# A change to a kernel

A Trainium2 kernel in raw Bass. Each change is traced through the code before it is run; then its result is given, and at the end why.

## The inputs

From the reference program:

~~~python
kernel_name = 'mk_gnn_preln_d2_gnn_r8_3c738c'
~~~

The reference program's inputs, by name, type and shape:

~~~text
x: float32 [1250, 768]
src: int32 [40000]
dst: int32 [40000]
L0_gnn_W1: float32 [768, 2048]
L0_gnn_att_src1: float32 [4, 512]
L0_gnn_att_dst1: float32 [4, 512]
L0_gnn_b1: float32 [2048]
L0_gnn_W2: float32 [2048, 768]
L0_gnn_att_src2: float32 [1, 768]
L0_gnn_att_dst2: float32 [1, 768]
L0_gnn_b2: float32 [768]
L1_gnn_W1: float32 [768, 768]
L1_gnn_b1: float32 [768]
L1_gnn_W2: float32 [768, 768]
L1_gnn_b2: float32 [768]
~~~

## The kernel

This version passes the check below. Parts that the changes do not touch are left out, as marked.

~~~python
import concourse.bass as bass
from concourse import mybir
from contextlib import ExitStack
import itertools
import math
fp32 = mybir.dt.float32
f32r = mybir.dt.float32r
bf16 = mybir.dt.bfloat16
u16 = mybir.dt.uint16
i32 = mybir.dt.int32
ALU = mybir.AluOpType
ACT = mybir.ActivationFunctionType
AX = mybir.AxisListType
P = 128
# ... lines 15 to 17 left out
HEADS, HID = 4, 512
T = (N + P - 1) // P
# ... lines 20 to 22 left out
KH = HID // P
# ... lines 24 to 43 left out
NC = len(CHUNKS)
G = 2
NG = T // G
HALF = D // 2
# ... lines 48 to 66 left out
        self.nc, self.at, self.end = nc, at, end
# ... lines 68 to 70 left out
        self.at = (start + size + 31) // 32 * 32
        assert self.at <= self.end, (name, self.at, self.end)
        return self.nc.alloc_sbuf_tensor_at(name, shape, dtype, offset=start)
class Memory:
    def __init__(self, nc, keep):
# ... lines 76 to 90 left out
        self.v2 = own("v2", [P, HEADS * KH, 2], fp32)
# ... lines 92 to 103 left out
        self.rows_all = Area(nc, self.at_rows, end)("rows", [P, T, DS], fp32)
        self.rows = self.rows_all[:, :, 0:D]
# ... lines 106 to 132 left out
        mem = Memory(nc, keep)
# ... lines 134 to 155 left out
def inverse_root(nc, chain, v, root, y, tmp):
# ... lines 157 to 159 left out
    chain(nc.vector.tensor_scalar(tmp, tmp, -0.5, 1.5, ALU.mult, ALU.add))
# ... lines 161 to 168 left out
    def chain(ins, wait=True):
# ... lines 170 to 174 left out
class Weights:
# ... lines 176 to 207 left out
    def hi(self, nc, act, q, c, g):
        n = CHUNKS[c][1]
        act.wait_ge(self.pf_ready, q * NG + g + 3)
        act.wait_ge(self.used, q * NG + g + 1)
        nc.scalar.activation(self.ring[0][:, g, :, 0:n], self.pf[:, (c * NG + g) % 2, :, 0:n], ACT.Copy)\
            .then_inc(self.hi_ready, 1)
# ... lines 214 to 228 left out
def shift_parts(nc, chain, mem, scores, done, ready, tiles=slice(0, T)):
# ... lines 230 to 232 left out
    chain(nc.vector.tensor_tensor(peak, amax, scores[0][:, tiles], ALU.add))
# ... lines 234 to 242 left out
def first_layer(nc, st, mem, x, src, dst, W2, b1, as2, ad2, h_scratch, w_in, a_in, load_weights, load_vectors, tile_in, later):
# ... lines 244 to 298 left out
    W1_TILES = [(k + 1) * D // HID + ((k + 1) * D % HID > 0) for k in range(KH)]
# ... lines 300 to 335 left out
    h_ready, h_out = sem("h_ready"), sem("h_out")
# ... lines 337 to 346 left out
    mem.top = top
    junk2 = sbx("junk2", [P, D], bf16)
    rden = sbx("rden", [P, NDT], fp32)
    oT = [sbx("oT_hi", [P, KH, CW], f32r), sbx("oT_lo", [P, KH, CW], f32r)]
# ... lines 351 to 356 left out
    w2 = [sbx("w2_hi", [P, KH, DS], f32r), sbx("w2_lo", [P, KH, DS], f32r)]
# ... lines 358 to 361 left out
    second = mem.rows_all[:, :, D], al02[:, :, 0]
    second_dest = mem.rows_all[:, :, D + 1], al02[:, :, HEADS]
    def dest_scores(h):
        return al[:, :, HEADS + h], al02[:, :, HEADS + h]
    p_g = [banks[:, 0, :], banks[:, 1, :]]
    p_a = banks[:, 2:6, :].rearrange("p (t b) c -> p t b c", b=2)
    p_o = banks[:, 6, :].rearrange("p (f c) -> p f c", f=KH)
    wt = Weights(Area(nc, mem.at_weights, mem.at_x), sem, "1", banks[:, 7, :].rearrange("p (a c) -> p a c", a=2))
# ... lines 370 to 373 left out
    turned, ohi_done, olo_done, ones_done = sem("turned"), sem("ohi_done"), sem("olo_done"), sem("ones_done")
    g_ready, g_out = sem("g_ready"), sem("g_out")
    zeroed = sem("zeroed")
    a2_in, scored, v2_done = sem("a2_in"), sem("second_slopes"), sem("v2_done")
    a2_early, w2_early = sem("a2_early"), [sem(f"w2_early{k}") for k in range(KH)]
# ... lines 379 to 389 left out
    def v2_count(h, k):
        return 2 * KH * h + 2 * (k + 1 if h == 0 else (2, 3, 0, 1).index(k) + 1)
# ... lines 392 to 416 left out
    with nc.Block() as block:
        @block.sync
        def _(sp):
# ... lines 420 to 426 left out
            for n in range(FIRST):
# ... lines 428 to 438 left out
                if n == FIRST - 1:
                    sp.wait_ge(v_done, 2 * KD * HEADS)
                    for k in range(KH):
                        sp.wait_ge(wlo_done, KD * (HEADS - 1) + W1_TILES[k])
                        sp.dma_start(w2_first[:, k, :], W2v[:, k, :]).then_inc(w2_early[k], 16)
                sp.wait_ge(h_out, n + 1)
                sp.dma_start(h_scratch[ORDER[i], :, n % T, :], stage[:, n % 2, :]).then_inc(spilled[n % 2], 16)
            def load_w2(i):
                sp.dma_start(w2_st[:, i % 2, :], W2v[:, i, :]).then_inc(w2_in[i % 2], 16)
            for j in range(2):
                sp.wait_ge(spilled[j], 16 * (FIRST // 2))
            sp.wait_ge(h_ready, HEADS * T)
            load_w2(0)
            load_w2(1)
            for a, vec in enumerate((as2, ad2)):
                sp.dma_start(a2bc[:, a, :], vec.to_broadcast([P, D])).then_inc(a2_in, 16)
            def load_bias(h):
                if h >= 1:
                    sp.wait_ge(z_done, h * NC + 1)
                sp.dma_start(b1bc[:, 0:HID], b1.rearrange("(a n) -> a n", a=HEADS)[h:h + 1, :].to_broadcast([P, HID])).then_inc(b_in, 16)
            load_bias(0)
            for h in range(HEADS):
                for k in (2, 3):
                    sp.wait_ge(w2lo_done, h * KH + k - 1)
                    load_w2(h * KH + k)
                if h + 1 < HEADS:
                    for k in (2, 3):
                        sp.wait_ge(w2lo_done, h * KH + k + 1)
                        load_w2((h + 1) * KH + k)
                    for k in (0, 1):
                        sp.wait_ge(v2_done, v2_count(h + 1, k + 2))
                        load_w2((h + 1) * KH + k)
                    for t in range(T):
                        sp.wait_ge(wt.used, (h + 1) * (NC * NG) + (t // G + 1))
                        sp.dma_start(hs[:, t, 1, 0:HID].bitcast(fp32), h_scratch[h + 1, :, t, :]).then_inc(tile_in[t], 16)
                    load_bias(h + 1)
            sp.wait_ge(deg_done, 1)
            half.sync(sp)
        @block.gpsimd
        def _(pool_):
            nc.gpsimd.memset(ident[:, :], 0.0).then_inc(made, 1)
            nc.gpsimd.memset(tri[:, :], 1.0).then_inc(made, 1)
            nc.gpsimd.memset(ones[:, :].bitcast(fp32), 1.0).then_inc(made, 1)
            nc.gpsimd.memset(pick[:, :].bitcast(fp32), 0.0).then_inc(made, 1)
            for a in range(2):
                nc.gpsimd.iota(w_i[:, a, :], pattern=[[WD, NW]], base=a * (WD - 1), channel_multiplier=0).then_inc(made, 1)
            nc.gpsimd.iota(c_i[:, 0, :], pattern=[[1, EJ]], base=1, channel_multiplier=EJ).then_inc(made, 1)
            nc.gpsimd.iota(c_i[:, 1, :], pattern=[[-1, EJ]], base=NCH, channel_multiplier=-EJ).then_inc(made, 1)
            nc.gpsimd.iota(steps[:, :, :], pattern=[[1, EJ], [-1, FIX]], base=0, channel_multiplier=EJ).then_inc(made, 1)
            nc.gpsimd.iota(base[:, :, :], pattern=[[-WK, NW], [0, FIX]], base=OFFSET, channel_multiplier=0).then_inc(made, 1)
            pool_.wait_ge(made, 10)
            nc.gpsimd.affine_select(out=ident[:, :], in_=ident[:, :], compare_op=ALU.not_equal, fill=1.0,
                                    base=0, pattern=[[-1, P]], channel_multiplier=1).then_inc(made, 1)
            nc.gpsimd.affine_select(out=tri[:, :], in_=tri[:, :], compare_op=ALU.is_ge, fill=0.0,
                                    base=0, pattern=[[1, NW]], channel_multiplier=-1).then_inc(made, 1)
            for r in range(2):
                nc.gpsimd.affine_select(out=pick[:, :], in_=pick[:, :].bitcast(fp32), compare_op=ALU.not_equal,
                                        fill=1.0, base=-r * 2 * T, pattern=[[-1, 2 * T]], channel_multiplier=1).then_inc(made, 1)
                pool_.wait_ge(made, 13 + r)
            nc.gpsimd.iota(codes[:, :, :, :], pattern=[[OFFSET, 2], [0, FIX], [1, WK]], base=0, channel_multiplier=0).then_inc(made, 1)
            nc.gpsimd.iota(place[:, :], pattern=[[1, NCH]], base=0, channel_multiplier=0).then_inc(made, 1)
            pool_.wait_ge(made, 16)
            for i, (t0, t1) in enumerate(PARTS):
                pool_.wait_ge(norm_ready, i + 1)
                for t in range(t0, t1):
                    nc.gpsimd.tensor_scalar(xr[:, t, :], xr[:, t, :], rstd[:, t:t + 1], nmr[:, t:t + 1],
                                            ALU.mult, ALU.add).then_inc(h_done, 1)
            nc.gpsimd.memset(counts[:, :, HELD * WD:NP], 0).then_inc(pad_counts, 1)
            pool_.wait_ge(rows_done, 1)
            pool_.wait_ge(wlo_done, HEADS * KD)
            pool_.wait_ge(v2_done, 2 * KH)
            nc.gpsimd.memset(hs[:, :, 0, HID:HID + 2].bitcast(fp32), 1.0).then_inc(ones_done, 1)
            nc.gpsimd.memset(hs[:, :, 0, HID + 2:HA].bitcast(fp32), 0.0).then_inc(ones_done, 1)
            nc.gpsimd.memset(hs[:, :, 1, HID:HA].bitcast(fp32), 0.0).then_inc(ones_done, 1)
            pool_.wait_ge(h_ready, HEADS * T)
# ... lines 514 to 520 stand in the diff
        @block.scalar
        def _(act):
            def weight_hi(i, ks=range(KD)):
                act.wait_ge(w_in, 16 * (i + 1))
                for k in ks:
                    if i >= 1:
                        if k < KD - 1:
                            act.wait_ge(w_free, (KD - 1) * (i - 1) + k + 1)
                        else:
                            act.wait_ge(h_ready, T * i)
                    nc.scalar.activation(w[0][:, k, :], w_st[:, k, :], ACT.Copy).then_inc(whi_done, 1)
            def count_out(g):
                wd, k = GROUPS[g]
                act.wait_ge(hot_used, wd + k)
                nc.scalar.activation(counts[:, :, wd * WD:(wd + k) * WD],
                                     count_bank(g)[:, 0:k * WK].rearrange("p (d s) -> p s d", s=T), ACT.Copy).then_inc(win_out, 1)
            act.dma_start(e_i[:, 0, :, :], src.rearrange("(p j e) -> p j e", j=EJ, e=EC)).then_inc(e_in, 16)
            act.dma_start(e_i[:, 1, :, :], dst.rearrange("(p j e) -> p j e", j=EJ, e=EC)).then_inc(e_in, 16)
            def deviations(i):
                tiles = slice(*PARTS[i])
                act.wait_ge(var_done, i + 1)
                nc.scalar.activation(root[:, tiles], ve[:, tiles], ACT.Sqrt).then_inc(roots, 1)
            def turned_hi(t):
                act.wait_ge(xt_done, t + 1)
                nc.scalar.activation(xT[0][:, :, t * P:(t + 1) * P], p_x[t % 2][:, 0:KD, :], ACT.Relu).then_inc(hi_done, 1)
            def edges_float():
                act.wait_ge(e_in, 32)
                nc.scalar.activation(e_f[:, :, :, :], e_i[:, :, :, :], ACT.Copy).then_inc(ef_ready, 1)
            def edges_out(sources, dests, n, done):
                act.wait_ge(done, 1)
                nc.scalar.activation(sources, p_e[:, 0, 0:n], ACT.Copy).then_inc(edges_out_done, 1)
                nc.scalar.activation(dests, p_e[:, 1, 0:n], ACT.Copy, scale=float(T)).then_inc(edges_out_done, 1)
            edges_float()
            deviations(0)
            weight_hi(0, range(0, 3))
            turned_hi(0)
            weight_hi(0, range(3, KD))
            turned_hi(1)
            edges_out(e_src[:, :], e_dst[:, :], NCH, et_done)
            deviations(1)
            for n in range(FIRST):
                if n + 2 < T:
                    turned_hi(n + 2)
                if n == FIRST - 2:
                    act.wait_ge(v_done, 2 * KD * HEADS)
                    nc.scalar.activation(vr[0][:, :, :], vcol[:, :, :], ACT.Copy).then_inc(vhi, 1)
                if n % T == T - 1:
                    weight_hi(n // T + 1)
                if n >= 2:
                    act.wait_ge(spilled[n % 2], 16 * (n // 2))
                act.wait_ge(h_ready, n + 1)
                nc.scalar.activation(stage[:, n % 2, :], p_h[n % 2], ACT.Copy).then_inc(h_out, 1)
                if n == 3:
                    deviations(2)
                if n == 6:
                    edges_out(s_i[:, :], d_f[:, :], NW * FIX, picked)
                for g in groups_after(n):
                    count_out(g)
            def row_hi(t):
                if t == HS_FREE:
                    act.wait_ge(v2_done, 2 * KH)
                n = FIRST + t
                act.wait_ge(h_ready, n + 1)
                nc.scalar.activation(hs[:, t, 0, 0:HID], p_h[n % 2], ACT.Copy).then_inc(hhi_done, 1)
            for i, (d0, n) in enumerate(SPANS):
                act.wait_ge(rows_done, i + 1)
                nc.scalar.activation(al_row[:, d0:d0 + n], p_row[0:NV, i, 0:n], ACT.Copy).then_inc(row_out, 1)
            for t in range(T - 3):
                row_hi(t)
            def degrees_out():
                act.wait_ge(d_step, T - 1)
                act.wait_ge(w2lo_done, HEADS * KH)
                for j in range(2):
                    nc.scalar.activation(deg_f[j][:, :], deg_sum[:, j * NP // 2:(j + 1) * NP // 2], ACT.Copy).then_inc(deg_f_ready, 1)
            for j in range(2):
                act.wait_ge(spilled[j], 16 * (FIRST // 2))
            act.wait_ge(al_ready, 2)
            def split_rows(h, g):
                if h == 0:
                    return
                for t in range(g * G, (g + 1) * G):
                    act.wait_ge(tile_in[t], (1 + h) * 16)
                    nc.scalar.activation(hs[:, t, 0, 0:HID], hs[:, t, 1, 0:HID].bitcast(fp32), ACT.Copy).then_inc(hhi_done, 1)
            def split_weights(h, ks):
                act.wait_ge(g_out, h * (NC * NB) + 2)
                for k in ks:
                    i = h * KH + k
                    act.wait_ge(w2_in[i % 2], 16 * w2_loads(h, k))
                    nc.scalar.activation(w2[0][:, k, 0:D], w2_st[:, i % 2, :], ACT.Copy).then_inc(w2hi_done, 1)
            def split_slopes(h):
                act.wait_ge(v2_done, 2 * KH * (h + 1))
                nc.scalar.activation(w2[0][:, :, D:DS], mem.v2[:, h * KH:(h + 1) * KH, :], ACT.Copy).then_inc(v2hi_done, 1)
            def elu_exp(q):
                act.wait_ge(z_done, q + 2)
                for dts, m in tile_groups(q):
                    for dt in range(NDT)[dts]:
                        nc.scalar.activation(pos[0:m, dt, :], z[0:m, dt, 0:HID], ACT.Relu)
                        last = nc.scalar.activation(ev[0:m, dt, :], z[0:m, dt, 0:HID], ACT.Exp)
                last.then_inc(exp_done, 1)
            def elu_hi(q, dt):
                m = rows_of(q % NC * NDT + dt)
                act.wait_ge(turned, q * NDT + dt + 1)
                nc.scalar.activation(oT[0][:, :, dt * P:dt * P + m], p_o[:, :, 0:m], ACT.Copy, bias=-1.0).then_inc(ohi_done, 1)
            for h in range(HEADS):
                scores = al[:, :, h], al02[:, :, h]
                for c in range(NC):
                    q = h * NC + c
                    last, second_last = before(q, 1), before(q, 2)
                    for g in range(NG):
# ... lines 630 to 643 stand in the diff
                        elu_exp(last)
                    if c == 0:
                        split_rows(h, 3)
                    if c == 1:
                        split_weights(h, range(2))
                        split_slopes(h)
# ... lines 650 to 657 stand in the diff
            def second_hi(t):
                act.wait_ge(wt.used, (SECOND + 1) * NG)
                act.wait_ge(top_step, tops_until((1, 2, 3, 4, 6, 7, 7, 7, 7, 7)[t]))
                act.wait_ge(g_out, final_row(t))
                nc.scalar.activation(hs2[0][:, t, 0:D], rows[:, t, :], ACT.Copy).then_inc(hi2_done, 1)
            for t in range(2):
                second_hi(t)
            elu_exp(SECOND - 1)
            for t in range(2, 4):
                second_hi(t)
            for dt in range(NDT):
                elu_hi(SECOND - 1, dt)
            for t in range(4, T - NDT):
                second_hi(t)
            for g in range(NG):
                wt.exps(nc, act, second, SECOND, 0, g)
                if g >= 1:
                    wt.hi(nc, act, SECOND, 0, g - 1)
                if 2 <= g < 2 + NDT:
                    second_hi(T - NDT + g - 2)
            wt.hi(nc, act, SECOND, 0, NG - 1)
            half.scalar(act)
        @block.vector
        def _(dve):
            chain = chain_on(dve, s_step)
            dve.sem_inc(wt.pf_ready, 2)
            dve.sem_inc(z_done, 1)
            dve.sem_inc(g_out, 2)
            def dest_spans():
                dve.wait_ge(ef_ready, 1)
                dests = e_f[:, 1, :, :].bitcast(fp32)
                chain(nc.vector.tensor_reduce(dmm[:, 0, :], dests, AX.X, ALU.min), False)
                chain(nc.vector.tensor_reduce(dmm[:, 1, :], dests, AX.X, ALU.max))
                dve.wait_ge(made, 10)
            def chunk_windows():
                of_window = lambda a: w_i[:, a, :].unsqueeze(1).to_broadcast([EP, EJ, NW])
                of_chunk = lambda v: v.unsqueeze(2).to_broadcast([EP, EJ, NW])
                chain(nc.vector.tensor_tensor(ov[:, 0, :, :], of_window(0), of_chunk(dmm[:, 1, :]), ALU.is_le), False)
                chain(nc.vector.tensor_tensor(ov[:, 1, :, :], of_window(1), of_chunk(dmm[:, 0, :]), ALU.is_ge))
                chain(nc.vector.tensor_tensor(ov[:, 0, :, :], ov[:, 0, :, :], ov[:, 1, :, :], ALU.mult))
                for a in range(2):
                    chain(nc.vector.tensor_tensor(met[:, a, :, :], ov[:, 0, :, :], of_chunk(c_i[:, a, :]), ALU.mult), a == 1)
                for a in range(2):
                    nc.vector.tensor_reduce(cand[:, a, :], met[:, a, :, :].rearrange("p j w -> p w j"), AX.X, ALU.max).then_inc(red_ready, 1)
            def edge_keys():
                dve.wait_ge(edges_out_done, 2)
                by_row = lambda v: v.rearrange("e (p j) -> e j p", j=EJ)
                by_turn = lambda v: v.rearrange("e (j p) -> e j p", j=EJ)
                chain(nc.vector.tensor_scalar(s_hi[:, 0:NCH], e_src[:, :], 7, None, ALU.logical_shift_right), False)
                chain(nc.vector.tensor_scalar(s_lo[:, 0:NCH], e_src[:, :], P - 1, None, ALU.bitwise_and))
                chain(nc.vector.tensor_tensor(by_row(key[:, :]), by_turn(e_dst[:, :]), by_turn(s_hi[:, 0:NCH]), ALU.add), False)
                chain(nc.vector.tensor_copy(by_row(low[:, :]), by_turn(s_lo[:, 0:NCH])))
            def window_bounds():
                dve.wait_ge(et_done, 2)
                chain(nc.vector.tensor_reduce(far[:, :], p_w[:, :, :], AX.X, ALU.max))
                chain(nc.vector.tensor_scalar(wc[:, 0:1], far[:, 1:2], -1.0, float(NCH), ALU.mult, ALU.add))
                chain(nc.vector.tensor_scalar(wc[:, 0:1], wc[:, 0:1], float(NCH - FIX), None, ALU.min))
                chain(nc.vector.tensor_scalar(wc[:, 1:2], wc[:, 0:1], float(FIX), far[:, 0:1], ALU.add, ALU.max))
                nc.vector.scalar_tensor_tensor(out=wc[:, 2:3], in0=wc[:, 1:2], scalar=-float(FIX), in1=wc[:, 0:1],
                                               op0=ALU.add, op1=ALU.subtract).then_inc(wc_ready, 1)
            def spread_chunks():
                dve.wait_ge(wr_done, 1)
                chain(nc.vector.tensor_copy(rows_of_w[:, :, :], p_r[:, :, :]))
                first = rows_of_w[0:EP, 0, :].unsqueeze(2).to_broadcast([EP, NW, FIX])
                for j in range(EJ):
                    nc.vector.tensor_tensor(spread[j][:, :, :], first, steps[:, j, :].unsqueeze(1).to_broadcast([EP, NW, FIX]),
                                            ALU.is_equal).then_inc(spread_ready, 1)
                chain(nc.vector.tensor_copy(until[:, :], rows_of_w[:, 2, :]), False)
                chain(nc.vector.tensor_tensor(reach[:, :], rows_of_w[:, 1, :], rows_of_w[:, 2, :], ALU.subtract), False)
                chain(nc.vector.tensor_scalar(total[:, :], rows_of_w[0:1, 2, NW - 1:NW], 1.0, None, ALU.max), False)
            def window_parts():
# ... lines 729 to 732 left out
                chain(nc.vector.tensor_tensor(split(d_f), split(d_f), base[:, :, :], ALU.add))
                for twin in range(2):
                    chain(nc.vector.tensor_copy(parts_of[:, :, 0, :, twin], split(s_lo)), False)
                    chain(nc.vector.tensor_tensor(parts_of[:, :, 1, :, twin], split(d_f), split(s_hi), ALU.add), twin == 1)
# ... lines 737 to 740 left out
            def factors(i):
                tiles = slice(*PARTS[i])
                nc.vector.tensor_scalar(ve[:, tiles], mv[:, tiles, 1], EPS, None, ALU.add).then_inc(var_done, 1)
# ... lines 744 to 747 left out
            def turned_lo(t):
                dve.wait_ge(hi_done, t + 1)
                hi = xT[0][:, :, t * P:(t + 1) * P].bitcast(fp32)
                nc.vector.scalar_tensor_tensor(out=xT[1][:, :, t * P:(t + 1) * P], in0=p_x[t % 2][:, 0:KD, :], scalar=0.0,
                                               in1=hi, op0=ALU.max, op1=ALU.subtract).then_inc(lo_done, 1)
# ... lines 753 to 765 left out
            def extra_chunks():
# ... lines 767 to 769 left out
                with dve.Fori(0, rounds) as r:
# ... lines 771 to 775 left out
                    nc.vector.tensor_reduce(at_w1[:, :], past[:, :], AX.X, ALU.add).then_inc(x_step, 1)
# ... lines 777 to 781 left out
                    nc.vector.tensor_reduce(chunk[:, :], here[:, :], AX.X, ALU.add).then_inc(x_step, 1)
                    after(6)
                    nc.vector.tensor_tensor(chunk[:, :], chunk[:, :], round_[:, :], ALU.add).then_inc(x_step, 1)
                    after(7)
                    nc.vector.tensor_scalar(round_[:, :], round_[:, :], 1.0, None, ALU.add).then_inc(x_step, 1)
# ... lines 787 to 790 left out
                    for a, v in enumerate((own_low, own_key)):
                        nc.vector.tensor_reduce(v[:, :], of_chunk[:, a, :], AX.X, ALU.add).then_inc(x_step, 1)
                    after(12)
                    nc.vector.scalar_tensor_tensor(out=own_key[:, :], in0=at_w1[0:EC, :], scalar=-float(WK), in1=own_key[:, :],
                                                   op0=ALU.mult, op1=ALU.add).then_inc(x_step, 1)
# ... lines 796 to 801 left out
                    nc.vector.tensor_tensor(of_window, of_window, count_bank(0)[:, 0:WK].rearrange("p (d s) -> p s d", s=T),
                                            ALU.add).then_inc(x_step, 1)
                dve.wait_ge(x_step, dve.snap(rounds * per + 1, min_val=1, max_val=NW * NCH * per + 1))
            def attention_column(i, k, a):
# ... lines 806 to 808 left out
                nc.vector.tensor_tensor_reduce(out=junk[:, a, :], in0=w_st[:, k, :], in1=abc[:, a, :], scale=1.0, scalar=0.0,
                                               op0=ALU.mult, op1=ALU.add,
# ... lines 811 to 820 left out
            def first_slopes(k):
                dve.wait_ge(a2_early, 32)
                dve.wait_ge(w2_early[k], 16)
                for a in range(2):
                    if k + a:
                        dve.wait_ge(v2_done, 2 * k + a)
                    nc.vector.tensor_tensor_reduce(out=junk3[:, :], in0=w2_first[:, k, :], in1=a2_first[:, a, :], scale=1.0, scalar=0.0,
                                                   op0=ALU.mult, op1=ALU.add,
                                                   accum_out=mem.v2[:, k, a:a + 1]).then_inc(v2_done, 1)
            def self_loops():
# ... lines 831 to 833 left out
                nc.vector.tensor_tensor(on, on, ident[:, :].unsqueeze(1).to_broadcast([P, T - 1, P]), ALU.add).then_inc(diag, 1)
                nc.vector.tensor_tensor(flat[:, lead:lead + P], flat[:, lead:lead + P], ident[:, :], ALU.add).then_inc(diag, 1)
# ... lines 836 to 891 left out
            def degree_sums(tiles):
                for t in tiles:
                    if t == 1:
                        dve.wait_ge(v2_done, 2 * KH * HEADS)
                    if t >= 2:
                        dve.wait_ge(d_step, t - 1)
                    nc.vector.tensor_tensor(deg_sum[:, :], counts[:, 0, :] if t == 1 else deg_sum[:, :], counts[:, t, :],
                                            ALU.add).then_inc(d_step, 1)
# ... lines 900 to 904 left out
            def take_top(acc, scores, t, cols=slice(0, NP)):
                score = scores[:, t:t + 1]
                allowed = mask[:, mask_slot(t), cols]
                if n_top[0]:
                    dve.wait_ge(top_step, n_top[0])
                if t == 0:
                    ins = nc.vector.tensor_scalar(acc[:, cols], allowed, score, None, ALU.add)
                else:
                    ins = nc.vector.scalar_tensor_tensor(out=acc[:, cols], in0=allowed, scalar=score, in1=acc[:, cols],
                                                         op0=ALU.add, op1=ALU.max)
# ... lines 915 to 918 left out
                    n_top[0] += 1
            for k in range(KH - 1):
                first_slopes(k)
            row_lo(0)
            dve.wait_ge(al_done, 1)
            nc.vector.tensor_copy(al[:, :, :], p_al).then_inc(al_ready, 1)
            dve.wait_ge(al_ready, 1)
            nc.vector.tensor_scalar(al02[:, :, :], al[:, :, :], SLOPE, None, ALU.mult).then_inc(al_ready, 1)
            dve.wait_ge(mask_ready, 2)
            for t in range(T):
                take_top(top0, al[:, :, 0], t)
                if t % 3 == 2:
                    row_lo(t // 3 + 1)
            row_lo(4)
            dve.wait_ge(top_t, 1)
            nc.vector.tensor_reduce(mem.amax[:, :], p_top0[:, 0:T, :], AX.X, ALU.max).then_inc(reduced, 1)
            shift_parts(nc, chain, mem, dest_scores(0), lambda: dve.wait_ge(reduced, 1), shift_ready)
            first_slopes(KH - 1)
            row_lo(5)
            dve.wait_ge(shift_t, 1)
            nc.vector.tensor_copy(shiftT[:, 0, :], p_s0).then_inc(shift_out, 1)
            row_lo(6)
            def split_rows(h, g):
                if h == 0:
                    return
                for t in range(g * G, (g + 1) * G):
                    dve.wait_ge(hhi_done, h * T + t + 1)
                    nc.vector.tensor_tensor(hs[:, t, 1, 0:HID], hs[:, t, 1, 0:HID].bitcast(fp32), hs[:, t, 0, 0:HID].bitcast(fp32),
                                            ALU.subtract).then_inc(hlo_done, 1)
            def split_weights(h, ks):
                for k in ks:
                    i = h * KH + k
                    dve.wait_ge(w2hi_done, i + 1)
                    nc.vector.tensor_tensor(w2[1][:, k, 0:D], w2_st[:, i % 2, :], w2[0][:, k, 0:D].bitcast(fp32),
                                            ALU.subtract).then_inc(w2lo_done, 1)
            def split_slopes(h):
                dve.wait_ge(v2hi_done, h + 1)
                nc.vector.tensor_tensor(w2[1][:, :, D:DS], mem.v2[:, h * KH:(h + 1) * KH, :], w2[0][:, :, D:DS].bitcast(fp32),
                                        ALU.subtract).then_inc(v2lo_done, 1)
            def normalize(q):
                h, first = q // NC, q % NC * NDT
                dve.wait_ge(wt.used, (q + 2) * NG)
                for dt in range(NDT):
                    m = rows_of(first + dt)
                    nc.vector.reciprocal(rden[0:m, dt:dt + 1], p_a[0:m, dt, 1, HID - HH:HID - HH + 1]).then_inc(rden_done, 1)
                if q % NC == 0:
                    dve.wait_ge(b_in, 16 * (h + 1))
                if q == 0:
                    dve.wait_ge(ones_done, 4)
                for dt in range(NDT):
                    m = rows_of(first + dt)
                    dve.wait_ge(rden_done, q * NDT + dt + 1)
                    last = nc.vector.scalar_tensor_tensor(out=z[0:m, dt, :].rearrange("p (b c) -> p b c", b=2), in0=p_a[0:m, dt, :, 0:HH],
                                                          scalar=rden[0:m, dt:dt + 1],
                                                          in1=b1bc[0:m, :].rearrange("p (b c) -> p b c", b=2),
                                                          op0=ALU.mult, op1=ALU.add)
                last.then_inc(z_done, 1)
            def elu_out(q):
                dve.wait_ge(exp_done, q + 1)
                for dts, m in tile_groups(q):
                    last = nc.vector.scalar_tensor_tensor(out=z[0:m, dts, 0:HID], in0=ev[0:m, dts, :], scalar=1.0, in1=pos[0:m, dts, :],
                                                          op0=ALU.min, op1=ALU.add)
                last.then_inc(o_done, 1)
            def elu_lo(q, dt):
                m = rows_of(q % NC * NDT + dt)
                dve.wait_ge(ohi_done, q * NDT + dt + 1)
                nc.vector.scalar_tensor_tensor(out=oT[1][:, :, dt * P:dt * P + m], in0=p_o[:, :, 0:m], scalar=-1.0,
                                               in1=oT[0][:, :, dt * P:dt * P + m].bitcast(fp32), op0=ALU.add, op1=ALU.subtract)\
                    .then_inc(olo_done, 1)
            def add_products(q, which):
                for i in which:
# ... lines 990 to 1000 stand in the diff
                nc.vector.tensor_scalar(al02[:, tiles, a * HEADS], mem.rows_all[:, tiles, D + a], SLOPE, None, ALU.mult).then_inc(scored, 1)
                n_slope[0] += 1
            def second_top(t, cols=slice(0, NP)):
                dve.wait_ge(g_out, scored_row(t))
                take_top(top, second[0], t, cols)
            def last_second_top(cols):
                t = T - 1
                dve.wait_ge(g_out, scored_row(t))
                dve.wait_ge(top_step, n_top[0])
                nc.vector.scalar_tensor_tensor(out=top[:, cols], in0=mask[:, mask_slot(t), cols], scalar=second[0][:, t:t + 1],
                                               in1=top[:, cols], op0=ALU.add, op1=ALU.max).then_inc(top_ready, 1)
            def second_lo(t):
                dve.wait_ge(hi2_done, t + 1)
                nc.vector.tensor_tensor(hs2[1][:, t, 0:D], rows[:, t, :], hs2[0][:, t, 0:D].bitcast(fp32),
                                        ALU.subtract).then_inc(lo2_done, 1)
            def weight_slope(h, k, a):
                n = v2_count(h, k) - 2 + a
                dve.wait_ge(a2_in, 32)
                dve.wait_ge(w2_in[k % 2], 16 * (3 * h + (0 if k >= 2 else 1)))
                dve.wait_ge(v2_done, n)
                nc.vector.tensor_tensor_reduce(out=junk2[:, :], in0=w2_st[:, k % 2, :], in1=a2bc[:, a, :], scale=1.0, scalar=0.0,
                                               op0=ALU.mult, op1=ALU.add,
                                               accum_out=mem.v2[:, h * KH + k, a:a + 1]).then_inc(v2_done, 1)
            def next_top(h, c, part):
                first = (0, 1, 2, 3, 5, 6, 8, 9, T, T, T)
                for t in range(first[2 * c + part], first[2 * c + part + 1]):
                    take_top(top, al[:, :, h + 1], t)
            def take_peaks(h, part):
                blocks = 3 * h + 1
                if part == 0:
                    dve.wait_ge(top_t, 2 * h + 2)
                    for b in range(2):
                        nc.vector.tensor_reduce(mem.amax[:, 4 * b:4 * b + 4],
                                                p_g[b].rearrange("p (k c) -> p k c", c=P), AX.X, ALU.max).then_inc(reduced, 1)
                else:
                    dve.wait_ge(top_t, 2 * h + 3)
                    nc.vector.tensor_reduce(mem.amax[:, 8:T], p_g[0][:, 0:(T - 8) * P].rearrange("p (k c) -> p k c", c=P),
                                            AX.X, ALU.max).then_inc(reduced, 1)
                    shift_parts(nc, chain, mem, dest_scores(h + 1), lambda: dve.wait_ge(reduced, blocks + 3), shift_ready)
            def keep_shift(h):
                dve.wait_ge(shift_t, h + 2)
                nc.vector.tensor_copy(shiftT[:, h + 1, :], p_g[1][0:4 * T, 0:P]).then_inc(shift_out, 1)
            for h in range(HEADS):
                final = h == HEADS - 1
                for c in range(NC):
                    q = h * NC + c
                    last, second_last = before(q, 1), before(q, 2)
                    for g in range(NG - 1):
                        if g == NG - 2 and c == 0 and h >= 1:
                            normalize(last)
                            add_products(second_last, range(1))
                        wt.weigh(nc, dve, counts, q, c, g)
                        if c == NC - 1 and not final and g <= 1:
                            take_peaks(h, g)
                        if second_last is not None and g == 0:
                            elu_lo(second_last, 0)
                        if q == 0 and g == 0:
                            row_lo(T - 3)
                        if g >= 1:
# ... lines 1060 to 1073 stand in the diff
                        if last is not None:
                            normalize(last)
                        if second_last is not None:
                            add_products(second_last, range(1))
                            if c == NC - 2 and not final:
                                weight_slope(h + 1, 2, 0)
                            if final:
                                degree_sums(DEGREES[c][0:1])
                            add_products(second_last, range(1, 2))
                    if c == 0:
                        split_rows(h, 2)
                    if c == NC - 1 and not final:
                        weight_slope(h + 1, 3, 0)
                    if not final:
                        next_top(h, c, 0)
                    else:
                        degree_sums(DEGREES[c][1:2])
                    if second_last is not None:
                        add_products(second_last, range(2, 3))
                    if c == NC - 1 and not final:
                        weight_slope(h + 1, 3, 1)
                    if not final:
                        next_top(h, c, 1)
                    elif c >= 2:
                        second_top((c - 2) * NDT)
                    else:
                        degree_sums(DEGREES[c][2:3])
                    if second_last is not None:
                        add_products(second_last, range(3, NB))
                    if c == 0:
                        split_rows(h, 3)
                    if last is not None:
                        elu_out(last)
                    if c == 1:
                        split_weights(h, range(2))
                        split_slopes(h)
                    wt.weigh(nc, dve, counts, q, c, NG - 1)
                    wt.lo(nc, dve, q, c, NG - 2)
                    wt.lo(nc, dve, q, c, NG - 1)
                    if c == 0:
                        split_rows(h, NG - 1)
                    if c == NC - 2 and not final:
                        weight_slope(h + 1, 2, 1)
                    if c == NC - 1 and not final:
                        for k in range(2):
                            for a in range(2):
                                weight_slope(h + 1, k, a)
                    if final and 2 <= c < NC - 1:
                        second_top((c - 2) * NDT + 1)
            end = SECOND - 1
            elu_lo(end - 1, 0)
            second_top(5)
            elu_lo(end - 1, 1)
            normalize(end)
            add_products(end - 1, range(1))
            second_lo(0)
            add_products(end - 1, range(1, 2))
            elu_out(end)
            second_lo(1)
            add_products(end - 1, range(2, 3))
            elu_lo(end, 0)
            second_lo(2)
            add_products(end - 1, range(3, NB))
            second_top(6)
            elu_lo(end, 1)
            second_top(7)
            add_products(end, range(1))
            second_top(8, FIRST_COLS)
            add_products(end, range(1, 2))
            last_second_top(FIRST_COLS)
            slope(slice(0, T), 0)
# ... lines 1145 to 1169 left out
            for b in range(2):
                nc.vector.tensor_reduce(mem.amax[:, NDT + 4 * b:NDT + 4 * b + 4],
                                        p_g[b].rearrange("p (k c) -> p k c", c=P), AX.X, ALU.max).then_inc(reduced, 1)
# ... lines 1173 to 1185 left out
        def _(pe):
# ... lines 1187 to 1307 left out
            def turn_next(h, s):
                if s == 2:
                    pe.wait_ge(top_ready, h + 2)
                    pe.wait_ge(g_out, (h * NC + 1) * NB + NB + 2)
                    for t in range(8):
                        last = nc.tensor.transpose(p_g[t // 4][:, t % 4 * P:(t % 4 + 1) * P], top[:, t * P:(t + 1) * P], ident[:, :])
                    last.then_inc(top_t, 1)
                if s == 4:
                    pe.wait_ge(reduced, 3 * h + 3)
                    for t in range(8, T):
                        last = nc.tensor.transpose(p_g[0][:, (t - 8) * P:(t - 7) * P], top[:, t * P:(t + 1) * P], ident[:, :])
                    last.then_inc(top_t, 1)
                if s == 7:
                    turn_shift(h + 1, p_g[1][0:4 * T, 0:P])
            def turn_out(q, dt):
# ... lines 1323 to 1325 left out
                for f in range(KH):
# ... lines 1327 to 1357 left out
            def products(q, which=range(NB)):
                h, c = q // NC, q % NC
                if c == 0:
                    pe.wait_ge(w2lo_done, h * KH + KH)
# ... lines 1362 to 1364 left out
                for i in which:
                    dt, half = product_halves(q)[i]
                    cols = half_columns(half)
                    m = rows_of(c * NDT + dt)
                    pe.wait_ge(olo_done, q * NDT + dt + 1)
                    pe.wait_ge(g_out, q * NB + i + 1)
                    k_terms = [(k, a, b) for k in range(KH) for a, b in ((0, 0), (0, 1), (1, 0))]
                    for j, (k, a, b) in enumerate(k_terms):
                        last = nc.tensor.matmul(p_g[i % 2][0:m, 0:cols.stop - cols.start], oT[a][:, k, dt * P:dt * P + m],
                                                w2[b][:, k, cols], start=j == 0,
# ... lines 1375 to 1394 left out
            def turn_rest():
                pe.wait_ge(top_ready, HEADS + 2)
                pe.wait_ge(g_out, SECOND * NB + 2)
                for t in range(NDT, T):
                    k = t - NDT
                    last = nc.tensor.transpose(p_g[k // 4][:, k % 4 * P:(k % 4 + 1) * P], top[:, t * P:(t + 1) * P], ident[:, :])
# ... lines 1401 to 1410 left out
def newton_root(nc, chain, y, v, half, steps):
    bits = y.bitcast(i32)
    chain(nc.vector.tensor_scalar(bits, v.bitcast(i32), 1, None, ALU.logical_shift_right))
    chain(nc.vector.tensor_scalar(bits, bits, -1.0, float(0x5F3759DF), ALU.mult, ALU.add))
    for _ in range(steps):
        chain(nc.vector.scalar_tensor_tensor(out=half, in0=y, scalar=-0.5, in1=v, op0=ALU.mult, op1=ALU.mult))
        chain(nc.vector.tensor_tensor(half, half, y, ALU.mult))
        chain(nc.vector.scalar_tensor_tensor(out=y, in0=half, scalar=1.5, in1=y, op0=ALU.add, op1=ALU.mult))
class Half:
    pass
def second_half(nc, st, mem, x, b2, G1, c1, G2, c2, x2_scratch, out, tile_in, banks, wt, g_ready, scores):
# ... lines 1422 to 1445 left out
    b_in, hi_done, lo_done, ones_done = (sem(n) for n in ("b2_in", "h2hi", "h2lo", "ones2"))
# ... lines 1447 to 1520 left out
    def sync(sp):
# ... lines 1522 to 1551 left out
        for d in range(T):
            for half in range(2):
                m = rows_of(d)
                cols = slice(half * HALF, (half + 1) * HALF)
                sp.wait_ge(f_done, 2 * d + half + 1)
                sp.dma_start(out[d * P:d * P + m, cols], xres[0:m, d, cols]).then_inc(stored, 16)
# ... lines 1558 to 1561 left out
    def scalar(act):
# ... lines 1563 to 1566 left out
        for c in range(1, NC):
            for g in range(NG):
                wt.exps(nc, act, scores, SECOND + c, c, g)
                if g >= 1:
                    wt.hi(nc, act, SECOND + c, c, g - 1)
            wt.hi(nc, act, SECOND + c, c, NG - 1)
# ... lines 1573 to 1652 left out
    def vector(dve):
        chain = chain_on(dve, s_step)
        nc.vector.tensor_reduce(dmax[:, :], deg[:, :], AX.X, ALU.max).then_inc(dmax_ready, 1)
        def residual(c):
            for t in range(c * NDT, (c + 1) * NDT):
                m = rows_of(t)
                dve.wait_ge(tile_in[t], 16 * (HEADS + 1))
                nc.vector.tensor_tensor(rows[0:m, t, :], rows[0:m, t, :], bbc[0:m, :], ALU.add).then_inc(biased, 1)
        def finish(t):
# ... lines 1662 to 1667 left out
            for half, (a, b) in enumerate(((0, AH), (AH, D))):
                last = nc.vector.scalar_tensor_tensor(out=rows[0:m, t, a:b], in0=p_a(t)[0:m, half, 0:b - a],
                                                      scalar=rden[0:m, dt:dt + 1], in1=rows[0:m, t, a:b],
                                                      op0=ALU.mult, op1=ALU.add)
# ... lines 1672 to 1708 left out
        nc.vector.tensor_scalar(norm[0][:, first_rows], mv[:, first_rows, 1], EPS, None, ALU.add).then_inc(var_done, 1)
# ... lines 1710 to 1716 left out
        def band_lo(c, groups):
# ... lines 1718 to 1720 left out
            for g in groups:
                dve.wait_ge(chi_done, c * NG + g + 1)
                cols = slice(g * G * n, (g + 1) * G * n)
                nc.vector.tensor_tensor(c_lo[:, cols].rearrange("p (g n) -> p g n", g=G), counts[:, g * G:(g + 1) * G, d0:d0 + n],
                                        c_hi[:, cols].rearrange("p (g n) -> p g n", g=G).bitcast(fp32), ALU.subtract)\
# ... lines 1726 to 1736 left out
        nc.vector.tensor_scalar(norm[0][:, late], mv[:, late, 1], EPS, None, ALU.add).then_inc(var_done, 1)
# ... lines 1738 to 1783 left out
        def bias_row(t):
            m = rows_of(t)
            dve.wait_ge(x2_in, 16 * T)
            nc.vector.tensor_tensor(xres[0:m, t, :], xres[0:m, t, :], cbc[0:m, :], ALU.add).then_inc(x2_biased, 1)
# ... lines 1788 to 1792 left out
        for d in range(T):
            m = rows_of(d)
            for half in range(2):
                cols = slice(half * HALF, (half + 1) * HALF)
                dve.wait_ge(f_ready, 2 * d + half + 1)
                dve.wait_ge(x2_biased, d + 1)
                nc.vector.scalar_tensor_tensor(out=xres[0:m, d, cols], in0=p_q(d)[0:m, half, :], scalar=dinv[0:m, d:d + 1],
                                               in1=xres[0:m, d, cols], op0=ALU.mult, op1=ALU.add).then_inc(f_done, 1)
# ... lines 1801 to 1989 left out
~~~

## The check

Each version is built for the chip and then run in the instruction-level simulator with its race detector on. The run must end, and the outputs must be finite and agree with the reference within bounds. A version can fail by a data race, a semaphore race, a deadlock, NaN or inf, wrong values, a read of memory that it has not written, or a refusal by the build. The simulator fills memory that was never written with NaN and refuses most reads of bytes that still belong to an earlier tile.

## Change 1, to the kernel above

~~~diff
--- before.py
+++ after.py
@@ -514,7 +514,7 @@
             nc.gpsimd.memset(b1bc[:, HID:HA], 0.0).then_inc(ones_done, 1)
             for j in range(2):
                 pool_.wait_ge(spilled[j], 16 * (FIRST // 2))
-            nc.gpsimd.memset(mem.rows_all[:, :, :], 0.0).then_inc(zeroed, 1)
+            nc.gpsimd.memset(mem.rows_all[96:P, T - 1, :], 0.0).then_inc(zeroed, 1)
             pool_.wait_ge(hi2_done, 6)
             half.ones(pool_)
             half.gpsimd(pool_)
@@ -630,14 +630,16 @@
                         wt.exps(nc, act, scores, q, c, g)
                         if second_last is not None and g == 0:
                             elu_hi(second_last, 0)
+                        if g >= 1:
+                            wt.hi(nc, act, q, c, g - 1)
                         if q == 0 and g <= 2:
                             row_hi(T - 3 + g)
-                        if g >= 1:
-                            wt.hi(nc, act, q, c, g - 1)
                         if second_last is not None and g == 1:
                             elu_hi(second_last, 1)
                         if c == 0 and 1 <= g <= 2:
                             split_rows(h, g - 1)
+                        if c == 2 and g == 1:
+                            split_weights(h, range(2, KH))
                     if c == 0:
                         split_rows(h, 2)
                     if last is not None:
@@ -650,8 +652,6 @@
                     wt.hi(nc, act, q, c, NG - 1)
                     if c == 0:
                         split_rows(h, 4)
-                    if c == 1:
-                        split_weights(h, range(2, KH))
             for dt in range(NDT):
                 elu_hi(SECOND - 2, dt)
             degrees_out()
@@ -990,11 +990,14 @@
                     dt, half = product_halves(q)[i]
                     t, cols = (q % NC) * NDT + dt, half_columns(half)
                     m = rows_of(t)
-                    if q == 0 and i == 0:
+                    if q == NC - 1 and i == 0:
                         dve.wait_ge(zeroed, 1)
                     dve.wait_ge(g_ready, q * NB + i + 1)
-                    acc = mem.rows_all[0:m, t, cols]
-                    nc.vector.tensor_tensor(acc, acc, p_g[i % 2][0:m, 0:cols.stop - cols.start], ALU.add).then_inc(g_out, 1)
+                    acc, new = mem.rows_all[0:m, t, cols], p_g[i % 2][0:m, 0:cols.stop - cols.start]
+                    if q < NC:
+                        nc.vector.tensor_copy(acc, new).then_inc(g_out, 1)
+                    else:
+                        nc.vector.tensor_tensor(acc, acc, new, ALU.add).then_inc(g_out, 1)
             n_slope = [0]
             def slope(tiles, a):
                 dve.wait_ge(g_out, scored_row(T - 1))
@@ -1060,14 +1063,14 @@
                             wt.lo(nc, dve, q, c, g - 1)
                         if second_last is not None and g == 1:
                             elu_lo(second_last, 1)
-                        if c == 2 and g == 1:
-                            split_weights(h, range(2, KH))
                         if q == 0 and 1 <= g <= 2:
                             row_lo(T - 3 + g)
                         if c == 0 and 1 <= g <= 2:
                             split_rows(h, g - 1)
                         if c == NC - 1 and not final and g == NG - 2:
                             keep_shift(h)
+                        if c == 2 and g == 2:
+                            split_weights(h, range(2, KH))
                     if c == 0 and h >= 1:
                         add_products(second_last, range(1, 2))
                     else:
~~~

### Trace

1. Hunks.
- GpSimd: the memset of `mem.rows_all[:, :, :]` shrinks to `[96:P, T - 1, :]`; `zeroed` still gets 1.
- ScalarE inner loop: `wt.hi(g - 1)` moves ahead of `row_hi(T - 3 + g)` (`hi_ready`, `hhi_done`, `p_h`, `wt.used`). `split_weights(h, range(2, KH))` is added at c == 2, g == 1 (`w2[0]`, `w2_st`, `w2hi_done`, `g_out`, `w2_in`).
- ScalarE: the same call is removed from the end of c == 1.
- VectorE `add_products`: the `zeroed` wait moves to q == NC - 1, i == 0; for q < NC the add becomes `tensor_copy` from `p_g` into `rows_all`.
- VectorE: `split_weights(h, range(2, KH))` moves from c == 2, g == 1 to c == 2, g == 2 (`w2[1]`, `w2lo_done`).

2. Constants. KH = 4. The ten-entry tuple in `second_hi` gives T = 10, so NG = 5. The tuple `first` has 11 entries, indexed up to 2c + 2, which fits NC = 5 and NDT = 2. `products` and `add_products` suggest NB = 4. N, `rows_of`, `product_halves` and `half_columns` are left out.

3. Is the new memset legal? It starts at partition 96 and covers 32 partitions of fp32 SBUF, one whole quadrant, on GpSimd. No PSUM operand is involved, so it is legal.

4. Who now writes `rows_all` first? For q = 0..4, `add_products` covers t = 2c + dt = 0..9, and both column halves, with `tensor_copy` on partitions 0:m. Later heads, q = 5..19, add onto those bytes. Columns D and D + 1 come from `w2[b][:, k, cols]`, whose columns D:DS are filled by `split_slopes`, so the halves reach DS. Full tiles t = 0..8 are thereby written on all 128 partitions. Tile 9 has m rows from the copy and rows 96:128 from the memset. `second[0][:, t:t + 1]`, `slope(slice(0, T), 0)` and `second_hi`'s `rows[:, t, :]` read all 128 partitions, so coverage needs m >= 96. N is left out; no printed line shows a gap.

5. Overlap of memset and copy in tile 9. Rows 96:m may be written by both. Tile 9 belongs to q = 4 = NC - 1, and `if q == NC - 1 and i == 0: dve.wait_ge(zeroed, 1)` comes before the first copy of that chunk. The memset therefore lands first, and every later VectorE reader follows this wait in queue order. ScalarE's `second_hi` is ordered through `g_out`. The copy reads one PSUM operand in fp32 and writes SBUF, which VectorE may do.

6. The removed wait at q == 0. `zeroed` also carried GpSimd's waits: `h_ready >= HEADS * T` and `spilled[j] >= 16 * (FIRST // 2)`. These matter because `rows_all` is placed at `at_rows` and may alias first-phase buffers. Do the copies for q = 0..3 still follow those events? `add_products(0, ...)` runs at c == 2 after `normalize(1)` in VectorE order, and after `normalize(0)` at c == 1, which waits `ones_done >= 4`. The fourth increment is the `b1bc` memset, issued after `pool_.wait_ge(h_ready, HEADS * T)`, so `h_ready` is covered. For the spills, ScalarE executes `act.wait_ge(spilled[j], 16 * (FIRST // 2))` before its head loop. The copy waits `g_ready`, from matmuls that wait `olo_done`; `elu_lo` waits `ohi_done`, incremented by `elu_hi` inside that loop. The chain spilled, `ohi_done`, `olo_done`, `g_ready` orders the spill DMAs before the first copy.

7. Swap at q == 0 on ScalarE. New order: g = 0: exps, `row_hi(7)`; g = 1: exps, `wt.hi(0)`, `row_hi(8)`; g = 2: exps, `wt.hi(1)`, `row_hi(9)`. `wt.hi(g)` waits `pf_ready >= g + 3` and `used >= g + 1`. On VectorE, g = 0 is `weigh(0)`, `row_lo(7)`; g = 1 is `weigh(1)`, `wt.lo(0)`, `row_lo(8)`. `pf_ready >= 3` comes from the preset 2 plus `weigh(0)`, which does not follow `row_lo(8)`. `pf_ready >= 4` comes from `weigh(1)`, which precedes `row_lo(9)`.

8. Could `wt.used` depend on the delayed rows? Before the change `wt.hi(0)` already stood ahead of `row_hi(9)`, and `wt.hi(1)` now does too, needing `used >= 2`. `normalize(q)` waits `used >= (q + 2) * NG`, which is 10 for q = 0. This shows an offset of NG = 5 increments before chunk 0's own groups, and `wt.hi` of chunk q, group g waits for group g of chunk q - 1. So for q = 0 the counts 1..5 come from something other than chunk 0's matmuls. Where these five are incremented is left out. If TensorE gave them after the last `h_ready` matmul, that matmul (tile 9, bank shared with tile 7) needs `row_hi(7)` and `row_lo(7)`, both issued at g = 0. No printed wait ties them to `row_hi(8)` or `row_hi(9)`.

9. ScalarE `split_weights(h, 2..3)` at c == 2, g == 1. Waits: `g_out >= h * 20 + 2`, and `w2_in`. The SP loads for k = 2, 3 wait `w2lo_done >= 4h + 1` and `4h + 2`, which VectorE gives at c == 1. Both are met without anything from c == 2. `w2hi_done` still counts i = 4h, 4h + 1, then 4h + 2, 4h + 3 in order. `weight_slope` for head h + 1 and the refill of `w2_st` stay behind `w2lo_done >= h * KH + k + 1`, which follows both reads of the slot through `w2hi_done`.

10. Does the later split close a cycle with TensorE? At c == 2, `products(5h)` waits `w2lo_done >= 4h + 4`, now given at VectorE g == 2. Ahead of it in VectorE order stand `weigh(0..2)`, `elu_lo(.., 0)`, `elu_lo(.., 1)`, `wt.lo(0)`, `wt.lo(1)`. These need ScalarE's exps(0..2), `elu_hi` 0 and 1, `wt.hi(0)`, `wt.hi(1)`. ScalarE's order is exps(1), `wt.hi(0)`, `elu_hi(1)`, split, exps(2), `wt.hi(1)`. `wt.hi(1)` waits `used >= 5q + 2`, group 1 of the previous chunk, long done. `elu_hi(.., 1)` needs `turned`, and `products` itself waits `olo_done` for dt = 0 and 1. The new dependencies are `weigh(2)`, through exps(2), and `wt.lo(1)`. If one of them needed TensorE work issued behind `products`, the queue would lock. TensorE's loop order is left out. The printed consumer, `add_products(second_last, range(1))`, sits after the g = 0..3 loop and `normalize(last)`.

11. Write-after-read on `w2`. `g_out >= 20h + 2` means all products of head h - 1 were evacuated, counting the preset 2, so `w2[0][:, 2:4]` is free. `w2[1]` follows via `w2hi_done`. On VectorE the last `add_products` of head h - 1 occurs at c == 1, ahead of the split, so that wait can be met.

12. Values. Copy followed by three adds equals zero plus four adds; `g_out` keeps one increment per call.

13. Weighing. No printed line yields a fault. The riskiest new access is the unguarded copy into `rows_all` for q = 0..3, closed by `ones_done >= 4` and the `spilled`, `ohi_done`, `g_ready` chain; the tile 9 overlap is closed by `dve.wait_ge(zeroed, 1)`. Remaining risks, in order: a deadlock through unseen TensorE order (steps 8, 10), and unwritten rows if m < 96 (step 4). The forecast is a pass.

Verdict before the run: it passes the check (chance of passing: 77 in 100).

### Result

The version failed with a data race.

~~~text
RaceCondition: Serialization hazard (Pool instruction with Q7 core 6 writing SBUF partitions 96-111 then Pool instruction with Q7 core 0 writing SBUF partitions 96-111): the earlier instruction is Pool instruction #36 and engine Pool is only synchronized with Pool instructions through #32 when the current instruction issues; two Q7 cores both reading, or both writing, the same 16 SBUF partitions at the same time can corrupt data and hang the Pool engine (seen on trn2 hardware). Make the Pool engine wait for the earlier instruction's completion before it issues the current one.
Earlier instruction:
I-578 :  PL Memset wait:S[h_ready]>=40 out=[dt.float32@b1bc_142_set+512:[[516, 128], [1, 4]]] mode=Const constant=0  update:S[ones_done]++1
Current instruction:
I-581 :  PL Memset wait:S[spilled1]>=240 out=[dt.float32@rows_73_set+746130:[[7700, 32], [1, 770]]] mode=Const constant=0  update:S[zeroed]++1
~~~

## Trying a fix

Pool instruction #36, I-578, is the `b1bc` memset on all 128 partitions, so Q7 core 6 writes partitions 96-111. I-581 is the new `mem.rows_all[96:P, T - 1, :]` memset. Cores count from its start partition, so core 0 writes 96-111. Before the change that memset began at partition 0 and each core kept its own partitions; narrowing it to `96:P` set off the fault. Pool waits only for `spilled`, which does not cover I-578, and is synchronized only through #32. A repair can order Pool behind I-578's completion. Its increment is the last of four on `ones_done`, so a wait for 4 supplies this and keeps the narrow memset. Afterwards `hi2_done >= 6` already follows `zeroed` through VectorE's wait and `g_out`, so `half.ones` needs no further wait.

~~~diff
--- before.py
+++ after.py
@@ -515,4 +515,5 @@
             for j in range(2):
                 pool_.wait_ge(spilled[j], 16 * (FIRST // 2))
+            pool_.wait_ge(ones_done, 4)
             nc.gpsimd.memset(mem.rows_all[96:P, T - 1, :], 0.0).then_inc(zeroed, 1)
             pool_.wait_ge(hi2_done, 6)
~~~

Three `hs` memsets and the `b1bc` memset each add 1 to `ones_done`, so 4 means all have completed before the narrow memset issues. Pool has already issued all four, so the wait closes no cycle, and it takes no memory. The report may have hidden a later fault: the moved weight splits against left-out TensorE order, or unwritten rows if the last tile has fewer than 96. Neither shows in printed lines, so a pass is likely. Chance of passing: 85 in 100.

The patched version passed the check.

The run confirms that the wait for `ones_done` at 4 removes the reported hazard and that no second fault stood behind it in the simulator; the patched version was not run on a chip. The patch cures the fault. It gives up only the overlap of the narrow memset with the four memsets that `ones_done` counts, of which the overlap with I-578 was the reported hazard, and keeps every hunk. The try's claim that `half.ones` needs no further wait rests on `final_row` and on the body of `half.ones`, which are left out; the passing run supports it, the printed lines alone do not. The moved weight splits passed as part of the whole; no run tested them alone.

## Why change 1 failed

Two Q7 cores must not write the same 16 partitions at once, even at different bytes; the message gives this rule. The Trainium skill, "GPSIMD Engine Reference", adds that consecutive Pool instructions are no barrier between cores. Before the change, both memsets started at partition 0, so one core wrote these partitions in its own order. The message reports corruption and hangs on trn2; this pair was not run on a chip.

The trace in hindsight. Step 3 went wrong: "It starts at partition 96 and covers 32 partitions of fp32 SBUF, one whole quadrant, on GpSimd. No PSUM operand is involved, so it is legal." It tested the operand alone and did not ask whether Pool program order sufficed. Step 5 checked the memset only against VectorE's copy and the later VectorE and ScalarE readers; step 6 quoted the `b1bc` memset only as an increment of `ones_done`. No step compared the new memset with its Pool neighbours. Step 13's "No printed line yields a fault" was therefore false, and its list of remaining risks left out the one that struck.

The code around the first hunk showed what was needed: a 128-partition memset, two `spilled` waits, then the only printed Pool instruction not starting at partition 0, with no `pool_.wait_ge` on `ones_done`. The skill's warning about Q7 cores called for that question.

The patched version keeps the reorderings of steps 8 and 10 and met no deadlock in the simulator. It also keeps the memset that starts at partition 96, and no read of unwritten rows was reported, so the m < 96 risk of step 4 did not show either.

To carry over. When a change adds or moves a GpSimd compute instruction, or changes its start partition, list the Pool instructions before and after it in which a different Q7 core serves the same 16 partitions, in any tensor. For each such pair in which both read, both write, or one reads what the other writes, check that a semaphore wait, directly or through another engine, or an explicit drain holds the later instruction until the earlier one has completed. Program order on Pool does not order different Q7 cores.
